# A change to a kernel

A Trainium2 kernel in raw Bass. Each change is traced through the code before it is run; then its result is given, and at the end why.

## The inputs

From the reference program:

~~~python
kernel_name = 'mk_xattn_seq_d2_seqx_r8_9fc186'
~~~

The reference program's inputs, by name, type and shape:

~~~text
x: float32 [64, 128, 128]
ctx_768: float32 [64, 77, 96]
L0_xattn_ln1_g: float32 [128]
L0_xattn_ln1_b: float32 [128]
L0_xattn_ln2_g: float32 [128]
L0_xattn_ln2_b: float32 [128]
L0_xattn_ln3_g: float32 [128]
L0_xattn_ln3_b: float32 [128]
L0_xattn_Wq1: float32 [128, 1024]
L0_xattn_Wk1: float32 [128, 1024]
L0_xattn_Wv1: float32 [128, 1024]
L0_xattn_Wo1: float32 [1024, 128]
L0_xattn_bo1: float32 [128]
L0_xattn_Wq2: float32 [128, 1024]
L0_xattn_Wk2: float32 [96, 1024]
L0_xattn_Wv2: float32 [96, 1024]
L0_xattn_Wo2: float32 [1024, 128]
L0_xattn_bo2: float32 [128]
L0_xattn_Wff1: float32 [128, 1024]
L0_xattn_bff1: float32 [1024]
L0_xattn_Wff2: float32 [512, 128]
L0_xattn_bff2: float32 [128]
L1_xattn_Wq1: float32 [128, 1024]
L1_xattn_Wk1: float32 [128, 1024]
L1_xattn_Wv1: float32 [128, 1024]
L1_xattn_Wo1: float32 [1024, 128]
L1_xattn_bo1: float32 [128]
L1_xattn_Wq2: float32 [128, 1024]
L1_xattn_Wk2: float32 [96, 1024]
L1_xattn_Wv2: float32 [96, 1024]
L1_xattn_Wo2: float32 [1024, 128]
L1_xattn_bo2: float32 [128]
L1_xattn_Wp: float32 [128, 1024]
L1_xattn_bp: float32 [1024]
L1_xattn_Wf: float32 [512, 128]
L1_xattn_bf: float32 [128]
L1_xattn_g1: float32 [128]
L1_xattn_b1: float32 [128]
L1_xattn_g2: float32 [128]
L1_xattn_b2: float32 [128]
L1_xattn_g3: float32 [128]
L1_xattn_b3: float32 [128]
~~~

## The kernel

This version passes the check below. Parts that the changes do not touch are left out, as marked.

~~~python
from contextlib import ExitStack
import concourse.bass as bass
from concourse import mybir
F32 = mybir.dt.float32
F32R = mybir.dt.float32r
ALU = mybir.AluOpType
ACT = mybir.ActivationFunctionType
AX = mybir.AxisListType
P = 128
HEADS, DH = 16, 64
INNER = HEADS * DH
CHUNKS = INNER // P
HG = 4
UPB = HEADS // HG
LAYERS = 2
EPS = 1e-5
PS_BANK = 512
# ... lines 18 to 23 stand in the diff
        self.name, self.B, self.G, self.J, self.E = name, batches, group, keys, kv_dim
        self.JP = keys + keys % 2
        self.GJ = group * self.JP
        self.HI = heads_per_item
        self.U = UPB * group
        self.UB = 2 * self.U
        self.NI = batches // (2 * group)
        self.groups = batches // group
        self.units = UPB * batches
# ... lines 33 to 35 left out
        for s in range(self.U):
            here = [("v", s // UPB, s % UPB)] if s % UPB < 2 else []
            here += [("w", rest.pop(0)) for _ in range(w_steps[s])]
            self.plan.append(here)
        assert not rest
# ... lines 41 to 43 left out
        self.items = self.w_per_group * self.groups + 2 * batches
    def body(self, last):
        out, n, w, v = [[] for _ in range(self.UB)], 0, 0, 0
        for s in range(self.UB):
            for it in self.plan[s % self.U]:
                if it[0] == "w":
                    if last and s >= self.U:
                        continue
                    out[s].append(("w", it[1], 1 - s // self.U, n, w))
                    w += 1
                else:
                    b = s // UPB + self.v_ahead
                    if last and b >= 2 * self.G:
                        continue
                    out[s].append(("v", b, it[2], n, v))
# ... lines 59 to 61 left out
    def v_count(self, i, b, first, last):
        if b < self.v_ahead:
            if first:
                return self.w_per_group + 2 * b + 2
            plan, off = self.body(False), b + 2 * self.G
            n = next(it[3] for s in plan for it in s if it[:3] == ("v", off, 1)) - self.items_per_body
        else:
            n = next(it[3] for s in self.body(last) for it in s if it[:3] == ("v", b, 1))
        return i * self.items_per_body + (self.items_prologue + n + 1)
    def w_count(self, i, s, first, last):
        g, item = s // self.U, (HG * (s % self.U) + HG - 1) // self.HI
        if g == 0:
            if first:
                return item + 1
            n = next(it[3] for st in self.body(False)[self.U:] for it in st if it[:2] == ("w", item)) - self.items_per_body
        else:
            n = next(it[3] for st in self.body(last)[:self.U] for it in st if it[:2] == ("w", item))
        return i * self.items_per_body + (self.items_prologue + n + 1)
    def prologue(self):
        out = [("w", j, 0, j, j) for j in range(self.w_per_group)]
        for b in range(self.v_ahead):
            for half in range(2):
                v = 2 * b + half
                out.append(("v", b, half, self.w_per_group + v, v))
        return out
def block_kernel(nc, x_in, ctx_t, wq_t, wk_t, wv, wo, bo, wk2_t, wv2, ln_g, ln_b, w1, b1, w2, out):
    B = x_in.shape[0]
    J2 = ctx_t.shape[2]
    E2 = ctx_t.shape[0]
    FF = w1.shape[2] // 2
    FC = FF // P
# ... lines 93 to 98 stand in the diff
    GMAX = 4
    ctx = ExitStack()
    with ctx:
        def sb(name, shape, dt=F32):
            return ctx.enter_context(nc.sbuf_tensor(name, shape, dt))
        def sem(name):
            return ctx.enter_context(nc.semaphore(name))
        x = sb("x", [P, B, P])
        stats = sb("stats", [P, B, 6])
        rstd = sb("rstd", [P, B])
        nmr = sb("nmr", [P, B])
        ident = sb("ident", [P, P])
        xn = sb("xn", [P, GMAX, P])
        xfull = sb("xfull", [P, GMAX * P])
        xt_hi = sb("xt_hi", [P, 2, GMAX * P], F32R)
        xt_lo = sb("xt_lo", [P, 2, GMAX * P], F32R)
# ... lines 115 to 120 left out
        wo_sb = sb("wo_sb", [P, CHUNKS, P])
        bo_bc = sb("bo_bc", [P, P])
        gb = sb("gb", [P, 3, 2])
# ... lines 124 to 126 left out
        v_sb = sb("v_sb", [P, VRING, INNER])
        probs = sb("probs", [P, PRING, HG, P])
        nmax = sb("nmax", [P, PRING, HG])
        rsum = sb("rsum", [P, PRING, HG])
        rrec = sb("rrec", [P, PRING, HG])
        pt = sb("pt", [P, 2, HG * P])
        ot = sb("ot", [P, 2, CHUNKS, P])
        ytmp = sb("ytmp", [P, P])
        fb = sb("fb", [P, 2 * FC])
        raw_q, raw_k = raw[:, 0, :], raw[:, 1, :]
        raw_v = v_sb[:, VRING - 1, :]
        f2_sb = wo_sb[:, 0:FC, :]
        craw = raw[0:E2, 1, 0:CROSS.GJ].rearrange("p (b j) -> p b j", b=GMAX)
        lnst = xfull[:, 0:6 * B].rearrange("p (s b) -> p s b", s=6)
        f1_hi = a_hi[:, 0:2 * FC, :].rearrange("p c n -> p (c n)")
        f1_lo = a_lo[:, 0:2 * FC, :].rearrange("p c n -> p (c n)")
        gel = probs[:].rearrange("p a b c -> p a (b c)")
        raw_f = raw[:, 0, :]
        hid = v_sb[:].rearrange("p (a b) (c n) -> p a (b c) n", a=2, n=FN)
# ... lines 146 to 148 left out
        tr_ps = bank("tr_ps")
        it_ps = [bank(f"it_ps{i}") for i in range(IBANKS)]
        ot_ps = bank("ot_ps")
        y_ps = bank("y_ps")
# ... lines 153 to 165 left out
        out_done = sem("out_done")
        S = {}
        for ph in PHASES:
            S[ph.name] = {k: sem(f"{ph.name}_{k}") for k in (
                "scores", "nmax", "exps", "recips", "normed", "turned", "pt", "pv", "ot", "y", "ysum",
                "resid", "item", "whi", "evac", "xn", "xnT", "xhi", "xfull", "xlo", "craw", "chi", "clo")}
        FS = {k: sem(f"ff_{k}") for k in ("xn", "xnT", "xhi", "xfull", "xlo", "gate", "a", "gelu", "hid",
                                          "y", "ysum", "resid")}
        CHAIN = 10
        CHAIN_LAYER = 3 * CHAIN
        RAW_DMAS = (2, 2, 1)
# ... lines 177 to 184 stand in the diff
                step(0, s, True, False)
            with eng.Fori(1, NI - 1) as i:
                for s in range(steps):
                    step(i, s, False, False)
            for s in range(steps + lag):
                step(NI - 1, s, False, True)
        def exists(ph_steps, s, first, last, lag):
            return not (first and s < lag) and not (last and s - lag >= ph_steps)
        @block.sync
        def _(sp):
            q = B // 4
            for c in range(4):
                sp.dma_start(x[:, c * q:(c + 1) * q, :],
                             x_in[c * q:(c + 1) * q].rearrange("b t d -> t b d")).then_inc(x_loaded[c], 16)
            for L in range(LAYERS):
                for n in range(3):
                    prev = L * 3 + n
                    if prev and n != 0:
                        sp.wait_ge(wprod_ps, L * 4 + 2 * n)
                    elif prev:
                        sp.wait_ge(f1_lo_s, L)
                    if n < 2:
                        ph, kt, vv = (SELF, wk_t, wv) if n == 0 else (CROSS, wk2_t, wv2)
                        E = ph.E
                        sp.dma_start(raw_q.rearrange("p (c n) -> p c n", c=CHUNKS),
                                     wq_t[L, n].rearrange("(c p) n -> p c n", p=P)).then_inc(raw_in, 16)
                        sp.dma_start(raw_k[:, 0:CHUNKS * E].rearrange("p (c n) -> p c n", c=CHUNKS),
                                     kt[L].rearrange("(c p) n -> p c n", p=P)).then_inc(raw_in, 16)
                    else:
                        sp.dma_start(raw_f, w1[L]).then_inc(raw_in, 16)
                        sp.dma_start(fb[:], b1[L]).then_inc(ln_in[n], 16)
# ... lines 216 to 222 stand in the diff
                    sp.wait_ge(phase_open, L * 3 + n + 1)
                    if n < 2:
                        sp.dma_start(wo_sb[:], wo[L, n].rearrange("(c p) n -> p c n", p=P)).then_inc(par_in, 16)
                    else:
                        sp.dma_start(f2_sb, w2[L].rearrange("(c p) n -> p c n", p=P)).then_inc(par_in, 16)
                    sp.dma_start(bo_bc[:], bo[L, n:n + 1, :].to_broadcast([P, P])).then_inc(par_in, 16)
                    if n == 1:
                        c = S[ph.name]
                        sp.wait_ge(wprod_ps, L * 4 + 4)
                        sp.dma_start(craw[:, :, 0:J2], ctx_t[:, 0:ph.G, :]).then_inc(c["craw"], 16)
# ... lines 233 to 243 stand in the diff
            eng.wait_ge(ln_in[n], 16 * (L + 1) * LN_DMAS[n])
        def par_ready(eng, L, n):
            eng.wait_ge(par_in, 16 * 2 * (L * 3 + n + 1))
        @block.gpsimd
        def _(pool):
            nc.gpsimd.memset(ident[:], 0.0).then_inc(ident_zero, 1)
            pool.wait_ge(ident_zero, 1)
            nc.gpsimd.affine_select(out=ident[:], in_=ident[:], compare_op=ALU.not_equal, fill=1.0,
                                    base=0, pattern=[[-1, P]], channel_multiplier=1).then_inc(ident_ready, 1)
            def phase(ph, L):
                c = S[ph.name]
                base = L * ph.units
                def step(i, s, first, last):
                    if not exists(ph.UB, s, first, last, 0):
                        return
                    k = base + (i * ph.UB + s)
                    pr = probs[:, s % PRING, :, 0:ph.J]
                    pool.wait_ge(c["recips"], k + 1)
                    nc.gpsimd.tensor_tensor(pr, pr, rrec[:, s % PRING, :].unsqueeze(2).to_broadcast([P, HG, ph.J]),
                                            ALU.mult).then_inc(c["normed"], 1)
                bodies(pool, ph.NI, ph.UB, 0, step)
            for L in range(LAYERS):
                for ph in PHASES:
                    phase(ph, L)
        @block.tensor
        def _(pe):
            def three(out_, l_hi, l_lo, r_hi, r_lo):
# ... lines 271 to 282 stand in the diff
                E, J, JP = ph.E, ph.J, ph.JP
                units, items, groups, batches = L * ph.units, L * ph.items, L * ph.groups, L * ph.B
                raw_ready(pe, L, n)
                if n == 0 and L:
                    pe.wait_ge(FS["hid"], L * (B // FG) * FC)
                if n == 1:
                    pe.wait_ge(S["self"]["evac"], (L + 1) * SELF.items)
                for r in range(2):
                    for j in range(4):
                        for odd in range(2):
                            h = 8 * r + 2 * j + odd
                            rows = slice(DH * odd, DH * odd + DH)
                            last = nc.tensor.matmul(
                                (sc_ps if r == 0 else it_ps)[odd][0:E, j * P:(j + 1) * P],
                                raw_k[rows, (h // 2) * E:(h // 2 + 1) * E],
                                raw_q[rows, (h // 2) * P:(h // 2 + 1) * P], start=True, stop=True)
                    last.then_inc(wprod_ps, 1)
                open_phase(pe, L, n)
                def kv(par, b=None):
                    hi, lo = (xt_hi, xt_lo) if n == 0 else (c_hi, c_lo)
                    if b is None:
                        return hi[0:E, par, 0:ph.GJ], lo[0:E, par, 0:ph.GJ]
                    return hi[0:E, par, b * JP:b * JP + J], lo[0:E, par, b * JP:b * JP + J]
                def item(it, base, off):
                    kind, a, z, m, q = it
                    dst = it_ps[(m + off) % IBANKS]
                    if m + off >= IBANKS:
                        pe.wait_ge(c["evac"], base + (m + 1 - IBANKS))
                    if kind == "w":
                        hi, lo = kv(z)
                        for t in range(ph.HI):
                            h = a * ph.HI + t
                            last = three(dst[:, t * ph.GJ:(t + 1) * ph.GJ], a_hi[0:E, h, :], a_lo[0:E, h, :], hi, lo)
                    else:
                        hi, lo = kv((a // ph.G) % 2, a % ph.G)
                        cols = slice(z * PS_BANK, (z + 1) * PS_BANK)
                        last = three(dst[0:J, :], hi, lo, wv_hi[0:E, cols], wv_lo[0:E, cols])
                    last.then_inc(c["item"], 1)
                def kv_ready(g):
# ... lines 322 to 328 stand in the diff
                for it in ph.prologue():
                    item(it, items, 0)
                par_ready(pe, L, n)
                plans = {False: ph.body(False), True: ph.body(True)}
                def step(i, s, first, last_body):
                    k = units + (i * ph.UB + s)
                    if exists(ph.UB, s, first, last_body, 0):
                        g, gs, b = s // ph.U, s % ph.U, s // UPB
                        if gs < UPB:
                            pe.wait_ge(c["evac"], items + ph.w_count(i, s, first, last_body))
                        if not (first and s < 2):
                            pe.wait_ge(c["exps"], k - 1)
                        bank_ = sc_ps[s % 2][:, 0:HG * JP]
                        h0 = HG * (s % UPB)
                        bg = b % ph.G
                        rows = slice(bg * P, (bg + 1) * P)
                        def w(t):
                            return t[:, g % 2, 0:HEADS * ph.GJ].rearrange("p (h j) -> p h j", h=HEADS)[
                                :, h0:h0 + HG, bg * JP:(bg + 1) * JP]
# ... lines 348 to 358 stand in the diff
                        if not (first and u < 1):
                            pe.wait_ge(c["pt"], k - T_LAG)
                        for t in range(HG):
# ... lines 362 to 420 stand in the diff
                            cols = slice(FF + ch * P, FF + (ch + 1) * P)
                            three(ga[:], f1_hi[:, cols], f1_lo[:, cols], hi, lo).then_inc(c["gate"], 1)
                            if not (first and s == 0 and ch < 2):
# ... lines 424 to 442 stand in the diff
            for L in range(LAYERS):
                for n, ph in enumerate(PHASES):
                    attention(n, ph, L)
                feed_forward(L)
        @block.scalar
        def _(act):
# ... lines 449 to 457 stand in the diff
                E, J, JP = ph.E, ph.J, ph.JP
                units, items, groups = L * ph.units, L * ph.items, L * ph.groups
                raw_ready(act, L, n)
                if L or n:
                    pw, pv_ = (FS["a"], L * (B // FG) * FC) if n == 0 else (S["self"]["item"], (L + 1) * SELF.items)
                    act.wait_ge(pw, pv_)
                for r in range(2):
                    act.wait_ge(wprod_ps, L * 4 + (2 * n + r + 1))
                    for odd in range(2):
                        src = (sc_ps if r == 0 else it_ps)[odd][0:E, :].rearrange("p (h n) -> p h n", h=4)
                        nc.scalar.activation(a_hi[0:E, 8 * r + odd:8 * r + 8:2, :], src, ACT.Copy,
                                             scale=DH ** -0.5).then_inc(wprod_hi, 1)
                std(L, n)
                act.wait_ge(raw_v_in, 16 * (2 * L + n + 1))
# ... lines 472 to 479 stand in the diff
                def item_hi(it, base, off):
                    kind, a, z, m, q = it
                    if kind == "w":
# ... lines 483 to 489 stand in the diff
                def step(i, s, first, last_body):
                    k = units + (i * ph.UB + s)
                    its = []
                    if exists(ph.UB, s, first, last_body, 0):
# ... lines 494 to 499 stand in the diff
                        if not (first and u < PRING):
                            act.wait_ge(c["turned"], k - EXP_LAG - PRING + 1)
                        for t in range(HG):
                            last = nc.scalar.activation(
                                probs[:, u % PRING, t, 0:J], sc_ps[u % 2][:, t * JP:t * JP + J], ACT.Exp,
                                bias=nmax[:, u % PRING, t:t + 1], scale=1.0,
                                accum_out=rsum[:, u % PRING, t:t + 1])
                        last.then_inc(c["exps"], 1)
                    for it in its[:1]:
                        item_hi(it, ib, ph.items_prologue)
                    if exists(ph.UB, s, first, last_body, T_LAG):
# ... lines 511 to 522 stand in the diff
                groups = L * (B // FG)
                raw_ready(act, L, 2)
                act.wait_ge(S["ctx"]["item"], (L + 1) * CROSS.items)
                nc.scalar.copy(f1_hi, raw_f).then_inc(f1_hi_s, 1)
# ... lines 527 to 533 stand in the diff
                    u = groups * FC + (i * (2 * FC) + s * FC)
                    for ch in range(FC):
                        act.wait_ge(c["gate"], u + (ch + 1))
                        if not (first and s == 0):
# ... lines 538 to 545 stand in the diff
                    attention(n, ph, L)
                feed_forward(L)
        @block.vector
        def _(dve):
            for b in range(B):
                if b % (B // 4) == 0:
                    dve.wait_ge(x_loaded[b // (B // 4)], 16)
                last = nc.vector.bn_stats(stats[:, b, :], x[:, b, :])
            last.then_inc(x_stats0, 1)
            dve.wait_ge(x_stats0, 1)
            def statistics(L, n, prev):
# ... lines 557 to 564 left out
                link(nc.vector.tensor_tensor(total, me, mo, ALU.add))
                link(nc.vector.tensor_tensor(diff, me, mo, ALU.subtract))
                link(nc.vector.tensor_tensor(q, qe, qo, ALU.add))
                link(nc.vector.tensor_tensor(diff, diff, diff, ALU.mult))
                link(nc.vector.scalar_tensor_tensor(out=q, in0=diff, scalar=P / 4.0, in1=q, op0=ALU.mult, op1=ALU.add))
                nc.vector.tensor_scalar(var, q, 1.0 / P, EPS, ALU.mult, ALU.add).then_inc(var_ready, 1)
                dve.wait_ge(std_ready, L * 3 + (n + 1))
                link(nc.vector.reciprocal(rstd[:], sd))
                link(nc.vector.tensor_tensor(t, rstd[:], rstd[:], ALU.mult))
                link(nc.vector.tensor_tensor(t, t, var, ALU.mult))
                link(nc.vector.tensor_scalar(t, t, -0.5, 1.5, ALU.mult, ALU.add))
                link(nc.vector.tensor_tensor(rstd[:], rstd[:], t, ALU.mult))
                assert done[0] == CHAIN
                nc.vector.scalar_tensor_tensor(out=nmr[:], in0=total, scalar=-0.5, in1=rstd[:],
                                               op0=ALU.mult, op1=ALU.mult).then_inc(phase_open, 1)
                dve.wait_ge(phase_open, L * 3 + (n + 1))
            def rows_norm(c, count, G, b0):
                for b in range(G):
                    bb = b0 + b
                    if b == 0 and count is not None:
                        dve.wait_ge(c["xnT"], count)
# ... lines 586 to 596 stand in the diff
            def residual(c, n, src, bb, b):
                dve.wait_ge(c["y"], bb + 1)
                nc.vector.tensor_tensor(ytmp[:], src, bo_bc[:], ALU.add).then_inc(c["ysum"], 1)
                dve.wait_ge(c["ysum"], bb + 1)
                nc.vector.tensor_tensor(x[:, b, :], x[:, b, :], ytmp[:], ALU.add).then_inc(c["resid"], 1)
                dve.wait_ge(c["resid"], bb + 1)
                nc.vector.bn_stats(stats[:, b, :], x[:, b, :]).then_inc(c["xstat"], 1)
            def attention(n, ph, L):
                c = S[ph.name]
                E, J, JP = ph.E, ph.J, ph.JP
                units, items, groups, batches = L * ph.units, L * ph.items, L * ph.groups, L * ph.B
                statistics(L, n, None)
                ln_ready(dve, L, n)
                rows_norm(c, None, ph.G, 0)
                for r in range(2):
                    for odd in range(2):
                        src = (sc_ps if r == 0 else it_ps)[odd][0:E, :].rearrange("p (h n) -> p h n", h=4)
                        heads = slice(8 * r + odd, 8 * r + 8, 2)
                        dve.wait_ge(wprod_hi, L * 8 + (4 * n + 2 * r + odd + 1))
                        nc.vector.scalar_tensor_tensor(out=a_lo[0:E, heads, :], in0=src, scalar=DH ** -0.5,
                                                       in1=a_hi[0:E, heads, :].bitcast(F32), op0=ALU.mult,
                                                       op1=ALU.subtract).then_inc(wprod_lo, 1)
# ... lines 619 to 626 stand in the diff
                                                c_hi[:, par, :].bitcast(F32), ALU.subtract).then_inc(c["clo"], 1)
                def item_lo(it, base, wbase, off, v_free):
                    kind, a, z, m, q = it
                    if kind == "w":
                        cols = slice(a * ph.HI * ph.GJ, (a + 1) * ph.HI * ph.GJ)
                        dve.wait_ge(c["whi"], wbase + (q + 1))
                        nc.vector.tensor_tensor(w_lo[:, z, cols], it_ps[(m + off) % IBANKS][:, 0:ph.HI * ph.GJ],
                                                w_hi[:, z, cols].bitcast(F32), ALU.subtract).then_inc(c["evac"], 1)
                    else:
                        dve.wait_ge(c["item"], base + (m + 1))
                        if v_free is not None:
# ... lines 638 to 648 stand in the diff
                    its = []
                    if exists(ph.UB, s, first, last_body, 0):
                        g, gs = s // ph.U, s % ph.U
                        ib = items + (i * ph.items_per_body + ph.items_prologue)
                        wb = L * (ph.w_per_group * ph.groups) + (i * (2 * ph.w_per_group) + ph.w_per_group)
                        its = plans[last_body][s]
                        def v_free(it):
# ... lines 656 to 668 stand in the diff
                        u = s - EXP_LAG
                        dve.wait_ge(c["exps"], k - EXP_LAG + 1)
# ... lines 671 to 691 stand in the diff
                c = FS
                groups, batches = L * (B // FG), L * B
                statistics(L, 2, None)
                ln_ready(dve, L, 2)
# ... lines 696 to 710 stand in the diff
                                dve.wait_ge(c["y"], batches + (g - 1) * FG)
# ... lines 712 to 723 stand in the diff
                S[ph.name]["xstat"] = sem(f"{ph.name}_xstat")
            FS["xstat"] = sem("ff_xstat")
            for L in range(LAYERS):
                for n, ph in enumerate(PHASES):
                    attention(n, ph, L)
                feed_forward(L)
def kernel(**inputs):
# ... lines 731 to 736 left out
    def both(f0, f1=None):
# ... lines 738 to 758 left out
    aps = {k: nc.dram_tensor("in_" + k, v.shape, mybir.dt.from_np(v.dtype), kind="ExternalInput").ap() for k, v in lay.items()}
# ... lines 760 to 762 left out
    r = run(nc, [{"in_" + k: v for k, v in lay.items()}], core_ids=[0])
    return r.results[0]["out_y"]
~~~

## The check

Each version is built for the chip and then run in the instruction-level simulator with its race detector on. The run must end, and the outputs must be finite and agree with the reference within bounds. A version can fail by a data race, a semaphore race, a deadlock, NaN or inf, wrong values, a read of memory that it has not written, or a refusal by the build. The simulator fills memory that was never written with NaN and refuses most reads of bytes that still belong to an earlier tile.

## Change 1, to the kernel above

~~~diff
--- before.py
+++ after.py
@@ -18,6 +18,7 @@
 VRING = 4
 PRING = 4
 EXP_LAG, T_LAG, PV_LAG, Y_LAG = 1, 3, 4, 5
+STORES = 8
 IBANKS = 3
 class Attention:
     def __init__(self, name, batches, group, keys, kv_dim, heads_per_item, w_steps):
@@ -93,6 +94,7 @@
     FG = 4
     FN = FG * P
     FNI = B // (2 * FG)
+    assert FC == FG
     SELF = Attention("self", B, 2, P, P, 2, [0, 0, 1, 2, 1, 1, 1, 2])
     CROSS = Attention("ctx", B, 4, J2, E2, 1, [0, 0, 1, 2, 1, 1, 1, 2] + 2 * [0, 1, 1, 2])
     PHASES = (SELF, CROSS)
@@ -177,8 +179,6 @@
         LN_DMAS = (1, 1, 2)
         def open_phase(eng, L, n):
             eng.wait_ge(phase_open, L * 3 + (n + 1))
-        def batch_of(i, ph_or_g, b):
-            return i * (2 * ph_or_g) + b
         block = ctx.enter_context(nc.Block())
         def bodies(eng, NI, steps, lag, step):
             for s in range(steps):
@@ -216,7 +216,7 @@
                     sp.dma_start(gb[:, n, :], ln_g[L, n]).then_inc(ln_in[n], 16)
                     if n < 2:
                         if n == 1:
-                            sp.wait_ge(S["self"]["pv"], (L + 1) * SELF.units)
+                            sp.wait_ge(S["self"]["pv"], (L + 1) * SELF.units // 2)
                         elif prev:
                             sp.wait_ge(FS["y"], L * B)
                         sp.dma_start(raw_v[0:E, :], vv[L]).then_inc(raw_v_in, 16)
@@ -233,11 +233,11 @@
                         with sp.Fori(1, ph.groups) as g:
                             sp.wait_ge(c["clo"], L * ph.groups + g)
                             sp.dma_start(craw[:, :, 0:J2], ctx_t[:, bass.ts(g, ph.G), :]).then_inc(c["craw"], 16)
-            sp.wait_ge(FS["resid"], LAYERS * B)
-            for c in range(4):
-                sp.dma_start(out[c * q:(c + 1) * q].rearrange("b t d -> t b d"),
-                             x[:, c * q:(c + 1) * q, :]).then_inc(out_done, 16)
-            sp.wait_ge(out_done, 64)
+            for c in range(STORES):
+                rows = slice(c * B // STORES, (c + 1) * B // STORES)
+                sp.wait_ge(FS["resid"], (LAYERS - 1) * B + rows.stop)
+                sp.dma_start(out[rows].rearrange("b t d -> t b d"), x[:, rows, :]).then_inc(out_done, 16)
+            sp.wait_ge(out_done, 16 * STORES)
         def raw_ready(eng, L, n):
             eng.wait_ge(raw_in, 16 * (L * sum(RAW_DMAS) + sum(RAW_DMAS[:n + 1])))
         def ln_ready(eng, L, n):
@@ -271,12 +271,10 @@
                 nc.tensor.matmul(out_, l_hi, r_hi, start=True, stop=False)
                 nc.tensor.matmul(out_, l_hi, r_lo, start=False, stop=False)
                 return nc.tensor.matmul(out_, l_lo, r_hi, start=False, stop=True)
-            def turn_rows(c, g_count, G, free_wait):
+            def turn_rows(c, dst, g_count, G):
                 pe.wait_ge(c["xn"], g_count)
-                for wsem, val in free_wait:
-                    pe.wait_ge(wsem, val)
                 for b in range(G):
-                    last = nc.tensor.transpose(y_ps[:, b * P:(b + 1) * P], xn[:, b, :], ident[:])
+                    last = nc.tensor.transpose(dst[:, b * P:(b + 1) * P], xn[:, b, :], ident[:])
                 last.then_inc(c["xnT"], 1)
             def attention(n, ph, L):
                 c = S[ph.name]
@@ -322,7 +320,7 @@
                     pe.wait_ge(c["xlo"], groups + g)
                     if n == 1:
                         pe.wait_ge(c["clo"], groups + g)
-                turn_rows(c, groups + 1, ph.G, ())
+                turn_rows(c, tr_ps, groups + 1, ph.G)
                 pe.wait_ge(wprod_lo, L * 8 + (4 * n + 4))
                 pe.wait_ge(wv_lo_s, L * 2 + (n + 1))
                 kv_ready(1)
@@ -348,11 +346,32 @@
                         three(bank_, xt_hi[:, g % 2, rows], xt_lo[:, g % 2, rows], w(w_hi), w(w_lo)).then_inc(c["scores"], 1)
                         its = plans[last_body][s]
                         ib = items + (i * ph.items_per_body + ph.items_prologue)
-                        early = 0 if gs == 2 else 1
-                        for it in its[:early]:
+                        more = not (last_body and g == 1)
+                        if gs == 1 and more:
+                            pe.wait_ge(c["xhi"], groups + (i * 2 + g + 2))
+                            pe.wait_ge(c["xfull"], groups + (i * 2 + g + 2))
+                        if gs == 2 and more:
+                            kv_ready(i * 2 + g + 2)
+                        for it in its[:1]:
                             item(it, ib, ph.items_prologue)
                     else:
                         its = []
+                    if exists(ph.UB, s, first, last_body, PV_LAG) and (s - PV_LAG) % 2:
+                        b = (s - PV_LAG) // UPB
+                        pair = units // 2 + (i * (ph.UB // 2) + (s - PV_LAG) // 2)
+                        pe.wait_ge(c["pt"], k - PV_LAG + 1)
+                        if not (first and s - PV_LAG == 1):
+                            pe.wait_ge(c["ot"], pair)
+                        if (s - PV_LAG) % UPB == 1:
+                            pe.wait_ge(c["evac"], items + ph.v_count(i, b, first, last_body))
+                        for u in (s - PV_LAG - 1, s - PV_LAG):
+                            h0 = HG * (u % UPB)
+                            for t in range(HG):
+                                col = (u % 2 * HG + t) // 2 * P
+                                last = nc.tensor.matmul(ot_ps[DH * (t % 2):DH * (t % 2) + DH, col:col + P],
+                                                        v_sb[0:J, b % VRING, (h0 + t) * DH:(h0 + t + 1) * DH],
+                                                        pt[0:J, u % 2, t * P:(t + 1) * P], start=True, stop=True)
+                        last.then_inc(c["pv"], 1)
                     if exists(ph.UB, s, first, last_body, T_LAG):
                         u = s - T_LAG
                         pe.wait_ge(c["normed"], k - T_LAG + 1)
@@ -362,59 +381,38 @@
                             last = nc.tensor.transpose(tr_ps[0:J, t * P:(t + 1) * P],
                                                        probs[:, u % PRING, t, 0:J], ident[:])
                         last.then_inc(c["turned"], 1)
-                    if its or s < ph.UB and s % ph.U == 1:
-                        more = not (last_body and g == 1)
-                        if gs == 1 and more:
-                            bd = i * (2 * ph.G) + g * ph.G
-                            fw = () if first and g == 0 else ((c["ysum"], batches + (bd - 1)),)
-                            turn_rows(c, groups + (i * 2 + g + 2), ph.G, fw)
-                        if gs == 2 and more:
-                            kv_ready(i * 2 + g + 2)
-                    for it in its[early if its else 0:]:
+                    for it in its[1:]:
                         item(it, ib, ph.items_prologue)
-                    if exists(ph.UB, s, first, last_body, PV_LAG):
-                        u = s - PV_LAG
-                        b = u // UPB
-                        pe.wait_ge(c["pt"], k - PV_LAG + 1)
-                        if not (first and u < 1):
-                            pe.wait_ge(c["ot"], k - PV_LAG)
-                        if u % UPB == 0:
-                            pe.wait_ge(c["evac"], items + ph.v_count(i, b, first, last_body))
-                        h0 = HG * (u % UPB)
-                        for t in range(HG):
-                            o = ot_ps[DH * (t % 2):DH * (t % 2) + DH, (t // 2) * P:(t // 2 + 1) * P]
-                            last = nc.tensor.matmul(o, v_sb[0:J, b % VRING, (h0 + t) * DH:(h0 + t + 1) * DH],
-                                                    pt[0:J, u % 2, t * P:(t + 1) * P], start=True, stop=True)
-                        last.then_inc(c["pv"], 1)
-                    if exists(ph.UB, s, first, last_body, Y_LAG) and (s - Y_LAG) % UPB:
-                        b, hg = (s - Y_LAG) // UPB, (s - Y_LAG) % UPB
-                        bb = batches + (i * (2 * ph.G) + b)
-                        pe.wait_ge(c["ot"], k - Y_LAG + 1)
-                        if hg == 1:
-                            if not (first and b < 1):
-                                pe.wait_ge(c["ysum"], bb)
-                            turned = 1 + (s + ph.U - 2) // ph.U
-                            pe.wait_ge(c["xlo"], groups + (i * 2 + (min(turned, 2) if last_body else turned)))
-                        for ch in range(0 if hg == 1 else 2 * hg, 2 * hg + 2):
+                    if exists(ph.UB, s, first, last_body, Y_LAG) and (s - Y_LAG) % 2:
+                        b, half = (s - Y_LAG) // UPB, (s - Y_LAG) % UPB // 2
+                        pe.wait_ge(c["ot"], units // 2 + (i * (ph.UB // 2) + (s - Y_LAG) // 2 + 1))
+                        if half == 0 and not (first and b < 1):
+                            pe.wait_ge(c["ysum"], batches + (i * (2 * ph.G) + b))
+                        for ch in range(half * CHUNKS // 2, (half + 1) * CHUNKS // 2):
                             last = nc.tensor.matmul(y_ps[:, 0:P], ot[:, b % 2, ch, :], wo_sb[:, ch, :],
                                                     start=(ch == 0), stop=(ch == CHUNKS - 1))
-                        if hg == UPB - 1:
+                        if half:
                             last.then_inc(c["y"], 1)
+                    if s < ph.UB and gs == 0 and more:
+                        if not (first and s < T_LAG):
+                            pe.wait_ge(c["pt"], k - T_LAG + 1)
+                        turn_rows(c, tr_ps, groups + (i * 2 + g + 2), ph.G)
                 bodies(pe, ph.NI, ph.UB, Y_LAG, step)
             def feed_forward(L):
                 c = FS
                 groups, batches = L * (B // FG), L * B
                 open_phase(pe, L, 2)
-                turn_rows(c, groups + 1, FG, ())
+                turn_rows(c, y_ps, groups + 1, FG)
                 pe.wait_ge(f1_lo_s, L + 1)
                 par_ready(pe, L, 2)
                 def step(i, s, first, last_body):
                     g = i * 2 + s
                     u = groups * FC + (i * (2 * FC) + s * FC)
-                    if exists(2, s, first, last_body, 0):
-                        pe.wait_ge(c["xlo"], groups + (g + 1))
-                        hi, lo = xt_hi[:, s % 2, :], xt_lo[:, s % 2, :]
-                        for ch in range(FC):
+                    hi, lo = xt_hi[:, s % 2, :], xt_lo[:, s % 2, :]
+                    for ch in range(FC):
+                        if exists(2, s, first, last_body, 0):
+                            if ch == 0:
+                                pe.wait_ge(c["xlo"], groups + (g + 1))
                             ga, aa = sc_ps[ch % 2], it_ps[ch % 2]
                             if not (first and s == 0 and ch < 2):
                                 pe.wait_ge(c["gelu"], u + (ch - 1))
@@ -424,19 +422,18 @@
                                 pe.wait_ge(c["hid"], u + (ch - 1))
                             cols = slice(ch * P, (ch + 1) * P)
                             three(aa[:], f1_hi[:, cols], f1_lo[:, cols], hi, lo).then_inc(c["a"], 1)
-                        if not (last_body and s == 1):
-                            turn_rows(c, groups + (g + 2), FG, ())
-                    if exists(2, s, first, last_body, 1):
-                        for b in range(FG):
-                            bb = batches + ((g - 1) * FG + b)
-                            if b == 0:
+                            if ch == 1 and not (last_body and s == 1):
+                                turn_rows(c, y_ps, groups + (g + 2), FG)
+                        if exists(2, s, first, last_body, 1):
+                            bb = batches + ((g - 1) * FG + ch)
+                            if ch == 0:
                                 pe.wait_ge(c["hid"], u)
-                            if not (first and s == 1 and b < 2):
+                            if not (first and s == 1 and ch < 2):
                                 pe.wait_ge(c["ysum"], bb - 1)
-                            for ch in range(FC):
-                                last = nc.tensor.matmul((ot_ps, tr_ps)[b % 2][:, 0:P],
-                                                        hid[:, (s - 1) % 2, ch, b * P:(b + 1) * P],
-                                                        f2_sb[:, ch, :], start=(ch == 0), stop=(ch == FC - 1))
+                            for hc in range(FC):
+                                last = nc.tensor.matmul((ot_ps, tr_ps)[ch % 2][:, 0:P],
+                                                        hid[:, (s - 1) % 2, hc, ch * P:(ch + 1) * P],
+                                                        f2_sb[:, hc, :], start=(hc == 0), stop=(hc == FC - 1))
                             last.then_inc(c["y"], 1)
                 bodies(pe, FNI, 2, 1, step)
             pe.wait_ge(ident_ready, 1)
@@ -449,9 +446,9 @@
             def std(L, n):
                 act.wait_ge(var_ready, L * 3 + (n + 1))
                 nc.scalar.activation(lnst[:, 4, :], lnst[:, 3, :], ACT.Sqrt).then_inc(std_ready, 1)
-            def rows_hi(c, n, count, G, par):
+            def rows_hi(c, n, src, count, G, par):
                 act.wait_ge(c["xnT"], count)
-                nc.scalar.activation(xt_hi[:, par, 0:G * P], y_ps[:, 0:G * P], ACT.Identity,
+                nc.scalar.activation(xt_hi[:, par, 0:G * P], src[:, 0:G * P], ACT.Identity,
                                      scale=gb[:, n, 0:1], bias=gb[:, n, 1:2]).then_inc(c["xhi"], 1)
             def attention(n, ph, L):
                 c = S[ph.name]
@@ -472,8 +469,7 @@
                 nc.scalar.copy(wv_hi[0:E, :], raw_v[0:E, :]).then_inc(wv_hi_s, 1)
                 open_phase(act, L, n)
                 ln_ready(act, L, n)
-                def group_in(g, par):
-                    rows_hi(c, n, groups + g, ph.G, par)
+                def context_hi(g, par):
                     if n == 1:
                         act.wait_ge(c["craw"], groups * 16 + g * 16)
                         nc.scalar.copy(c_hi[:, par, :], craw[:].rearrange("p b j -> p (b j)")).then_inc(c["chi"], 1)
@@ -483,7 +479,8 @@
                         act.wait_ge(c["item"], base + (m + 1))
                         nc.scalar.copy(w_hi[:, z, a * ph.HI * ph.GJ:(a + 1) * ph.HI * ph.GJ],
                                        it_ps[(m + off) % IBANKS][:, 0:ph.HI * ph.GJ]).then_inc(c["whi"], 1)
-                group_in(1, 0)
+                rows_hi(c, n, tr_ps, groups + 1, ph.G, 0)
+                context_hi(1, 0)
                 for it in ph.prologue():
                     item_hi(it, items, 0)
                 plans = {False: ph.body(False), True: ph.body(True)}
@@ -494,6 +491,9 @@
                         g, gs = s // ph.U, s % ph.U
                         ib = items + (i * ph.items_per_body + ph.items_prologue)
                         its = plans[last_body][s]
+                        more = not (last_body and g == 1)
+                        if gs == 1 and more:
+                            rows_hi(c, n, tr_ps, groups + (i * 2 + g + 2), ph.G, 1 - g)
                     if exists(ph.UB, s, first, last_body, EXP_LAG):
                         u = s - EXP_LAG
                         act.wait_ge(c["nmax"], k - EXP_LAG + 1)
@@ -511,12 +511,12 @@
                         u = s - T_LAG
                         act.wait_ge(c["turned"], k - T_LAG + 1)
                         if not (first and u < 2):
-                            act.wait_ge(c["pv"], k - T_LAG - 1)
+                            act.wait_ge(c["pv"], units // 2 + (i * (ph.UB // 2) + u // 2))
                         nc.scalar.copy(pt[0:J, u % 2, :], tr_ps[0:J, :]).then_inc(c["pt"], 1)
                     for it in its[1:]:
                         item_hi(it, ib, ph.items_prologue)
-                    if s < ph.UB and gs == 1 and not (last_body and g == 1):
-                        group_in(i * 2 + g + 2, 1 - g)
+                    if s < ph.UB and gs == 0 and more:
+                        context_hi(i * 2 + g + 2, 1 - g)
                 bodies(act, ph.NI, ph.UB, T_LAG, step)
             def feed_forward(L):
                 c = FS
@@ -527,7 +527,7 @@
                 std(L, 2)
                 open_phase(act, L, 2)
                 ln_ready(act, L, 2)
-                rows_hi(c, 2, groups + 1, FG, 0)
+                rows_hi(c, 2, y_ps, groups + 1, FG, 0)
                 def step(i, s, first, last_body):
                     if not exists(2, s, first, last_body, 0):
                         return
@@ -538,8 +538,8 @@
                             act.wait_ge(c["hid"], u + (ch + 1 - FC))
                         nc.scalar.activation(gel[:, ch, :], sc_ps[ch % 2][:], ACT.Gelu,
                                              bias=fb[:, FC + ch:FC + ch + 1], scale=1.0).then_inc(c["gelu"], 1)
-                    if not (last_body and s == 1):
-                        rows_hi(c, 2, groups + (i * 2 + s + 2), FG, 1 - s)
+                        if ch == 1 and not (last_body and s == 1):
+                            rows_hi(c, 2, y_ps, groups + (i * 2 + s + 2), FG, 1 - s)
                 bodies(act, FNI, 2, 0, step)
             for L in range(LAYERS):
                 for n, ph in enumerate(PHASES):
@@ -586,11 +586,12 @@
                     ins = nc.vector.tensor_scalar(xn[:, b, :], x[:, bb, :], rstd[:, bass.ds(bb, 1)],
                                                   nmr[:, bass.ds(bb, 1)], ALU.mult, ALU.add)
                 ins.then_inc(c["xn"], 1)
-            def rows_lo(c, n, count, G, par):
+            def rows_full(c, n, src, count, G):
                 dve.wait_ge(c["xnT"], count)
+                nc.vector.tensor_scalar(xfull[:, 0:G * P], src[:, 0:G * P],
+                                        gb[:, n, 0:1], gb[:, n, 1:2], ALU.mult, ALU.add).then_inc(c["xfull"], 1)
+            def rows_lo(c, count, G, par):
                 dve.wait_ge(c["xhi"], count)
-                nc.vector.tensor_scalar(xfull[:, 0:G * P], y_ps[:, 0:G * P], gb[:, n, 0:1], gb[:, n, 1:2],
-                                        ALU.mult, ALU.add).then_inc(c["xfull"], 1)
                 dve.wait_ge(c["xfull"], count)
                 nc.vector.tensor_tensor(xt_lo[:, par, 0:G * P], xfull[:, 0:G * P],
                                         xt_hi[:, par, 0:G * P].bitcast(F32), ALU.subtract).then_inc(c["xlo"], 1)
@@ -619,8 +620,7 @@
                 dve.wait_ge(wv_hi_s, L * 2 + (n + 1))
                 nc.vector.tensor_tensor(wv_lo[0:E, :], raw_v[0:E, :], wv_hi[0:E, :].bitcast(F32),
                                         ALU.subtract).then_inc(wv_lo_s, 1)
-                def group_in(g, par):
-                    rows_lo(c, n, groups + g, ph.G, par)
+                def context_lo(g, par):
                     if n == 1:
                         dve.wait_ge(c["chi"], groups + g)
                         nc.vector.tensor_tensor(c_lo[:, par, :], craw[:].rearrange("p b j -> p (b j)"),
@@ -638,11 +638,14 @@
                             dve.wait_ge(c["pv"], v_free)
                         nc.vector.tensor_copy(v_sb[0:J, a % VRING, z * PS_BANK:(z + 1) * PS_BANK],
                                               it_ps[(m + off) % IBANKS][0:J, :]).then_inc(c["evac"], 1)
-                group_in(1, 0)
+                rows_full(c, n, tr_ps, groups + 1, ph.G)
+                rows_lo(c, groups + 1, ph.G, 0)
+                context_lo(1, 0)
                 par_ready(dve, L, n)
                 dve.wait_ge(wv_lo_s, L * 2 + (n + 1))
                 for it in ph.prologue():
                     item_lo(it, items, L * (ph.w_per_group * ph.groups), 0, None)
+                rows_norm(c, groups + 1, ph.G, ph.G)
                 plans = {False: ph.body(False), True: ph.body(True)}
                 def step(i, s, first, last_body):
                     k = units + (i * ph.UB + s)
@@ -656,13 +659,16 @@
                             b = it[1]
                             if first and b < VRING:
                                 return None
-                            return units + (i * ph.UB + (b - VRING + 1) * UPB)
+                            return units // 2 + (i * (ph.UB // 2) + (b - VRING + 1) * UPB // 2)
+                        more = not (last_body and g == 1)
+                        if gs == 1 and more:
+                            rows_full(c, n, tr_ps, groups + (i * 2 + g + 2), ph.G)
                         dve.wait_ge(c["scores"], k + 1)
                         nc.vector.tensor_reduce(nmax[:, s % PRING, :],
                                                 sc_ps[s % 2][:, 0:HG * JP].rearrange("p (h j) -> p h j", h=HG)[:, :, 0:J],
                                                 AX.X, ALU.max, negate=True).then_inc(c["nmax"], 1)
-                        if gs == 0 and not (last_body and g == 1):
-                            rows_norm(c, groups + (i * 2 + g + 1), ph.G, i * (2 * ph.G) + (g + 1) * ph.G)
+                        if gs == 1 and more:
+                            rows_lo(c, groups + (i * 2 + g + 2), ph.G, 1 - g)
                         for it in its[:1]:
                             item_lo(it, ib, wb, ph.items_prologue, v_free(it))
                     if exists(ph.UB, s, first, last_body, EXP_LAG):
@@ -671,21 +677,21 @@
                         nc.vector.reciprocal(rrec[:, u % PRING, :], rsum[:, u % PRING, :]).then_inc(c["recips"], 1)
                     for it in its[1:]:
                         item_lo(it, ib, wb, ph.items_prologue, v_free(it))
-                    if exists(ph.UB, s, first, last_body, PV_LAG):
-                        u = s - PV_LAG
-                        b = u // UPB
-                        dve.wait_ge(c["pv"], k - PV_LAG + 1)
-                        if u % UPB == 0 and not (first and b < 2):
+                    if exists(ph.UB, s, first, last_body, PV_LAG) and (s - PV_LAG) % 2:
+                        b, half = (s - PV_LAG) // UPB, (s - PV_LAG) % UPB // 2
+                        dve.wait_ge(c["pv"], units // 2 + (i * (ph.UB // 2) + (s - PV_LAG) // 2 + 1))
+                        if half == 0 and not (first and b < 2):
                             dve.wait_ge(c["y"], batches + (i * (2 * ph.G) + b - 1))
-                        h2 = (HG // 2) * (u % UPB)
-                        nc.vector.tensor_copy(ot[:, b % 2, h2:h2 + HG // 2, :],
-                                              ot_ps[:, 0:HG // 2 * P].rearrange("p (c n) -> p c n", n=P)).then_inc(c["ot"], 1)
+                        nc.vector.tensor_copy(ot[:, b % 2, half * CHUNKS // 2:(half + 1) * CHUNKS // 2, :],
+                                              ot_ps[:].rearrange("p (c n) -> p c n", n=P)).then_inc(c["ot"], 1)
                     if exists(ph.UB, s, first, last_body, Y_LAG) and (s - Y_LAG) % UPB == UPB - 1:
                         b = (s - Y_LAG) // UPB
                         bl = i * (2 * ph.G) + b
                         residual(c, n, y_ps[:, 0:P], batches + bl, bl)
-                    if s < ph.UB and gs == 1 and not (last_body and g == 1):
-                        group_in(i * 2 + g + 2, 1 - g)
+                    if s < ph.UB and gs == 0 and more:
+                        context_lo(i * 2 + g + 2, 1 - g)
+                    if s < ph.UB and gs == ph.U - 1 and not last_body:
+                        rows_norm(c, groups + (i * 2 + g + 2), ph.G, i * (2 * ph.G) + (g + 2) * ph.G)
                 bodies(dve, ph.NI, ph.UB, Y_LAG, step)
                 dve.wait_ge(c["xstat"], batches + ph.B)
             def feed_forward(L):
@@ -696,15 +702,19 @@
                 rows_norm(c, None, FG, 0)
                 dve.wait_ge(f1_hi_s, L + 1)
                 nc.vector.tensor_tensor(f1_lo, raw_f, f1_hi.bitcast(F32), ALU.subtract).then_inc(f1_lo_s, 1)
-                rows_lo(c, 2, groups + 1, FG, 0)
+                rows_full(c, 2, y_ps, groups + 1, FG)
+                rows_lo(c, groups + 1, FG, 0)
+                rows_norm(c, groups + 1, FG, FG)
                 par_ready(dve, L, 2)
                 def step(i, s, first, last_body):
                     g = i * 2 + s
                     u = groups * FC + (i * (2 * FC) + s * FC)
-                    if exists(2, s, first, last_body, 0):
-                        if not (last_body and s == 1):
-                            rows_norm(c, groups + (g + 1), FG, i * (2 * FG) + (s + 1) * FG)
-                        for ch in range(FC):
+                    here = exists(2, s, first, last_body, 0)
+                    for ch in range(FC):
+                        if here:
+                            more = not (last_body and s == 1)
+                            if ch == 2 and more:
+                                rows_full(c, 2, y_ps, groups + (g + 2), FG)
                             dve.wait_ge(c["a"], u + (ch + 1))
                             dve.wait_ge(c["gelu"], u + (ch + 1))
                             if ch == 0 and not (first and s < 2):
@@ -712,12 +722,13 @@
                             nc.vector.scalar_tensor_tensor(out=hid[:, s % 2, ch, :], in0=it_ps[ch % 2][:],
                                                            scalar=fb[:, ch:ch + 1], in1=gel[:, ch, :],
                                                            op0=ALU.add, op1=ALU.mult).then_inc(c["hid"], 1)
-                        if not (last_body and s == 1):
-                            rows_lo(c, 2, groups + (g + 2), FG, 1 - s)
-                    if exists(2, s, first, last_body, 1):
-                        for b in range(FG):
-                            bl = i * (2 * FG) + (s - 1) * FG + b
-                            residual(c, 2, (ot_ps, tr_ps)[b % 2][:, 0:P], batches + bl, bl)
+                            if ch == 2 and more:
+                                rows_lo(c, groups + (g + 2), FG, 1 - s)
+                        if exists(2, s, first, last_body, 1):
+                            bl = i * (2 * FG) + (s - 1) * FG + ch
+                            residual(c, 2, (ot_ps, tr_ps)[ch % 2][:, 0:P], batches + bl, bl)
+                    if here and not last_body:
+                        rows_norm(c, groups + (g + 2), FG, i * (2 * FG) + (s + 2) * FG)
                 bodies(dve, FNI, 2, 1, step)
                 dve.wait_ge(c["xstat"], batches + B)
             for ph in (*PHASES,):
~~~

### Trace

1. The hunks, in order.
   - `STORES = 8` and `assert FC == FG` are added; `batch_of` is removed.
   - The SP wait on self `pv` is halved, and the final store is cut into 8 pieces gated on `resid`.
   - PE: `turn_rows` takes a `dst`. Attention uses `tr_ps` in place of `y_ps`; the feed-forward stays on `y_ps`.
   - PE: `pv` is issued per pair of steps into all of `ot_ps`, ahead of the probs transposes. `y` is issued per half. `turn_rows` moves to the end of gs 0.
   - ACT: `rows_hi` moves to the head of gs 1 and `context_hi` to the tail of gs 0. The `pv` count is halved.
   - DVE: `rows_lo` is split into `rows_full` and `rows_lo`. `rows_norm` runs a group ahead. `ot` is copied per pair, and `context_lo` moves.
   - Feed-forward: y matmuls and residuals are interleaved with the `ch` loop, with `turn_rows` at ch 1 and `rows_full` at ch 2.

2. Stores. Piece c waits `resid >= (LAYERS - 1) * B + rows.stop`. Residuals run in batch order and nothing rewrites x afterwards (`bn_stats` only reads it). Eight DMAs of 16 give `16 * STORES`. Closed.

3. Do the paired `pv` counts fit? PE fires at odd s: s=5 does u=0,1 (pair 0), s=7 does u=2,3, and s=1 of a later body does u=-4,-3 with `(s - PV_LAG) // 2` = -2. The last body reaches s=UB+3, u=UB-2 and UB-1, inside UB+5 steps. ACT overwrites `pt[u%2]` after `pv >= u//2`: u=2 needs 1, which is pair 0. For u=3 the same count covers slot 1. `v_free` gives (b-3)*2 pairs, all of batch b-4. SP's `(L + 1) * SELF.units // 2` equals the phase total. These agree.

4. Can the `pt`/`pv` pair deadlock? At odd s, ACT's copy for u=s-3 needs the pair issued at PE step s. That block now stands before the transpose of u=s-3 and needs only `pt` of s-4 (ACT step s-1) and `ot` of the previous pair (DVE step s-2). No cycle arises there.

5. `ot_ps` layout. `col = (u % 2 * HG + t) // 2 * P` gives columns 0,0,1,1 then 2,2,3,3 in units of P, which are chunks h//2 of that half. DVE copies four chunks to `half * CHUNKS // 2`. For y, s=6 takes half 0 and s=8 half 1, start at ch 0 and stop at ch 7. Nothing else writes `y_ps` between the halves now that attention turns go to `tr_ps`, so no second start clears that accumulation. The `ysum` wait guards half 0. The removed `xlo` wait protected only the shared `y_ps`.

6. Is `tr_ps` safe between its two uses? At the end of gs 0, PE waits `pt >= k - T_LAG + 1`, so ACT has read the probs transposes. On the first trip (s=0) the earlier rows were covered by `kv_ready(1)` through `xlo`. At gs 1 PE waits both `xhi` and `xfull` before it transposes probs again. Write against read is ordered.

7. `xn` counts. The prologue produces groups 1 and 2. DVE at gs=U-1 with i=0, g=0 produces the third, and PE at s=U wants 0*2+1+2=3. In the last body PE wants 2*NI, produced in body NI-2 at g=1. Each overwrite waits for the matching `xnT`. Balanced.

8. Could `context_hi`, now without the preceding `xnT` wait, overwrite `c_hi[:, 1 - g]` while PE reads it? ACT at that step has passed `nmax` of step s-1, hence `scores` of s-1, hence all PE work before it, since the Trainium skill states that matmuls complete in program order. The old group's w items use that parity a group earlier. The v items for its last batch come `v_ahead` batches earlier; `v_ahead`'s value is left out, but with any value of at least 1 they are issued at least three steps before. DVE's `c_lo` write is behind `scores` of the same step. Ordered.

9. Parity of xt. `rows_hi` writes `xt_hi[1-g]` after `xnT`, behind all scores of the old group on PE; `xt_lo` likewise. `kv_ready` at gs 2 precedes the w items that read them.

10. Feed-forward. PE at ch 1 turns into `y_ps` after `xlo >= g+1`. y for b=ch waits `ysum` two batches back, and DVE does hid ch then residual ch. The `a` wait at ch needs hid ch-2, which DVE reaches after residual ch-3, whose y is already issued. No cycle. Batch numbers match the old ones.

11. The split of `rows_lo` deserves its own check. Before, DVE ran `dve.wait_ge(c["xnT"], count)`, then `dve.wait_ge(c["xhi"], count)`, then read `y_ps`. So VectorE touched the bank only after ScalarE's activation had finished reading it. Now `rows_full` waits `xnT` alone and reads `src`, while `rows_hi` on ACT also waits `xnT` alone and reads the same `src`. What orders the two reads of the bank?

12. In the prologue, PE's one `last.then_inc(c["xnT"], 1)` releases both. ACT issues `rows_hi(c, n, tr_ps, groups + 1, ph.G, 0)` and DVE `rows_full(c, n, tr_ps, groups + 1, ph.G)`; neither waits on `xhi` or `xfull`. Both cover `tr_ps[:, 0:G*P]`: 256 columns for self and 512 for cross, on all four quadrants. The same pairing recurs at gs 1, and on `y_ps` in the feed-forward. PE's later wait on both semaphores does not separate the readers.

13. The Trainium skill's PSUM page says that two different engines on one bank and quadrant at once raise `PSUM_COLLISION`, names ScalarE read with VectorE read, and reports wrong data for colliding readers. The other printed double reads keep an order: `w_lo` waits `whi`, `a_lo` waits `wprod_hi`, and exp waits `nmax`. This is the one pair left open.

14. Weighing. Counts, buffers, layouts and slot reuse close. The open place is the unordered ACT and DVE read of one PSUM bank, met first at the self prologue of layer 0. Whether the check reports two reads as a conflict is the doubt, as no write is involved. By the chip's rule it is a PSUM bank conflict, so a data race is the forecast, with a pass as the close alternative.

Verdict before the run: it fails with a data race (chance of passing: 47 in 100).

### Result

The version failed with a data race.

~~~text
PsumBankConflict: PSUM bank conflict (core 0): Activation READ(tr_ps) and the earlier DVE READ(tr_ps) both use PSUM bank 2, partitions 0-31, and nothing orders them: the earlier instruction is DVE instruction #84 and engine Activation is only synchronized with DVE instructions through #78.
Prior Instruction I-14298 : DVE TensorScalarPtr wait:S[self_xnT]>=1 out=[dt.float32@xfull_set:[[512, 128], [1, 256]]] in=[dt.float32@tr_ps_set:[[512, 128], [1, 256]], dt.float32@gb_set:[[6, 128], [1, 1]], dt.float32@gb_set+1:[[6, 128], [1, 1]]] op0=AluOpType.mult reverse0=False op1=AluOpType.add reverse1=False apply_transpose=False is_tensor_scalar_addr=False is_scalar_tensor_tensor=False is_tensor_tensor_scan=False negate_second_output=False  update:S[self_xfull]++1
Current Instruction I-10078 : ACT Activation wait:S[self_xnT]>=1 out=[dt.float32r@xt_hi_set:[[1024, 128], [1, 256]]] in=[dt.float32@tr_ps_set:[[512, 128], [1, 256]], dt.float32@gb_set+1:[[6, 128], [1, 1]], dt.float32@gb_set:[[6, 128], [1, 1]], 0] func=ActivationFunctionType.Identity  update:S[self_xhi]++1
~~~

## Trying a fix

Steps 11 to 13 hold. ACT `rows_hi` and DVE `rows_full` read `tr_ps` (bank 2) on `self_xnT` >= 1 alone. Moving the old `xhi` wait ahead of `rows_full`'s read restores their order at every call, `y_ps` included.

~~~diff
--- before.py
+++ after.py
@@ -589,8 +589,8 @@
             def rows_full(c, n, src, count, G):
                 dve.wait_ge(c["xnT"], count)
+                dve.wait_ge(c["xhi"], count)
                 nc.vector.tensor_scalar(xfull[:, 0:G * P], src[:, 0:G * P],
                                         gb[:, n, 0:1], gb[:, n, 1:2], ALU.mult, ALU.add).then_inc(c["xfull"], 1)
             def rows_lo(c, count, G, par):
-                dve.wait_ge(c["xhi"], count)
                 dve.wait_ge(c["xfull"], count)
                 nc.vector.tensor_tensor(xt_lo[:, par, 0:G * P], xfull[:, 0:G * P],
~~~

ScalarE's read now ends before VectorE's starts, and PE's `xfull` or `xlo` wait covers both before the bank is rewritten. ACT reaches `rows_hi` at gs 1, or at ch 1 in the feed-forward, without needing DVE work behind `rows_full`, so no cycle forms. `rows_lo` stays behind `xhi` by program order and no count changes. The remaining risk is a second fault in the reordered pairs or in left-out lines, hidden because the run stopped in the first prologue. Chance of passing: 85 in 100.

The patched version passed the check.

The run confirms the cure: with the `xhi` wait in `rows_full` no two reads of `src` are left unordered, and the check ends clean; the patched version was not run on a chip. It gives up the overlap of the two reads, which the bank forbids. A wait on `xfull` in `rows_hi` would order them the other way round. The cross-phase and `y_ps` calls were mended by the same line, not tested alone.

## Why change 1 failed

Before the change, `rows_lo` waited `dve.wait_ge(c["xhi"], count)` ahead of VectorE's read, so ScalarE's activation had finished with the bank. The deciding rule is on the PSUM page of the Trainium skill: no two engines may be on one bank and quadrant together, reads included. That page measured ScalarE-read with VectorE-read raising `PSUM_COLLISION` and mostly wrong data, so a chip is exposed whenever the two overlap.

The trace in hindsight. The forecast was right. Steps 11 and 12 decided it, and step 13 brought the rule. The result settles step 14's doubt whether two reads with no write are reported: they are.

Step 4's "needs only" is too narrow: when `(s - PV_LAG) % UPB == 1` the pair also waits `evac` for the batch's v items. The patched version keeps that wait and ends, so the step's conclusion of no cycle stands. Step 8 rested on the left-out `v_ahead`. Step 13's "one pair left open" was checked on the pairs it lists, and the patched version, which orders only that pair anew, supports it by passing. The message names only the self-phase pair; the same pairing in the cross phase and on `y_ps` follows from the code, but no run showed it alone.

To carry over. When a helper is split or its wait moved in a kernel where two engines access the same quadrant of one PSUM bank, check that some wait still orders the two accesses, even when both only read; a shared producer semaphore orders neither reader against the other.
